# A change to a kernel

A Trainium2 kernel in raw Bass. Each change is traced through the code before it is run; then its result is given, and at the end why.

## The inputs

From the reference program:

~~~python
kernel_name = 'mk_xattn_ffn_d4_seqx_r8_7e9906'
~~~

The reference program's inputs, by name, type and shape:

~~~text
x: float32 [8, 128, 256]
ctx_2048: float32 [8, 128, 256]
L0_xattn_ln_w: float32 [256]
L0_xattn_ln_b: float32 [256]
L0_xattn_wq: float32 [2048, 256]
L0_xattn_wq_scale: float32 []
L0_xattn_q_in_scale: float32 [256]
L0_xattn_wqx: float32 [2048, 256]
L0_xattn_wqx_scale: float32 []
L0_xattn_qx_in_scale: float32 [256]
L0_xattn_wk: float32 [1024, 256]
L0_xattn_wk_scale: float32 []
L0_xattn_k_in_scale: float32 [256]
L0_xattn_wv: float32 [1024, 256]
L0_xattn_wv_scale: float32 []
L0_xattn_v_in_scale: float32 [256]
L0_xattn_w_kv_x: float32 [2048, 256]
L0_xattn_qln_w: float32 [128]
L0_xattn_qln_b: float32 [128]
L0_xattn_kln_w: float32 [128]
L0_xattn_kln_b: float32 [128]
L0_xattn_qxln_w: float32 [128]
L0_xattn_qxln_b: float32 [128]
L0_xattn_kxln_w: float32 [128]
L0_xattn_kxln_b: float32 [128]
L0_xattn_wproj: float32 [256, 4096]
L0_xattn_proj_w_scale: float32 []
L0_xattn_proj_in_scale: float32 []
L0_xattn_proj_smooth: float32 [4096]
L0_ffn_gate_weight: float32 [32, 256]
L0_ffn_gate_up_proj: float32 [32, 192, 256]
L0_ffn_down_proj: float32 [32, 256, 96]
L0_ffn_layer_alpha: float32 []
L1_xattn_q_w: float32 [256, 2048]
L1_xattn_q_b: float32 [2048]
L1_xattn_k_w: float32 [256, 2048]
L1_xattn_k_b: float32 [2048]
L1_xattn_v_w: float32 [256, 2048]
L1_xattn_v_b: float32 [2048]
L1_xattn_ki_w: float32 [256, 2048]
L1_xattn_ki_b: float32 [2048]
L1_xattn_vi_w: float32 [256, 2048]
L1_xattn_vi_b: float32 [2048]
L1_xattn_o_w: float32 [2048, 256]
L1_xattn_o_b: float32 [256]
L1_xattn_nq_s: float32 [2048]
L1_xattn_nkt_s: float32 [2048]
L1_xattn_nki_s: float32 [2048]
L1_ffn_Wr: float32 [256, 8]
L1_ffn_br: float32 [8]
L1_ffn_Wd: float32 [8, 256, 16]
L1_ffn_bd: float32 [8, 16]
L1_ffn_Wu: float32 [8, 16, 256]
L1_ffn_bu: float32 [8, 256]
L2_xattn_Wh: float32 [2, 128, 128]
L2_xattn_wg_w: float32 [256, 256]
L2_xattn_wo_w: float32 [256, 256]
L2_xattn_gn_gamma: float32 [256]
L2_xattn_gn_beta: float32 [256]
L2_ffn_w1: float32 [1024, 256]
L2_ffn_w2: float32 [256, 1024]
L3_xattn_Wq: float32 [256, 2048]
L3_xattn_Wk: float32 [256, 512]
L3_xattn_Wv: float32 [256, 512]
L3_xattn_Wo: float32 [2048, 256]
L3_xattn_q_norm_w: float32 [128]
L3_xattn_k_norm_w: float32 [128]
L3_ffn_gate_w: float32 [8, 256]
L3_ffn_w1: float32 [8, 256, 176]
L3_ffn_w2: float32 [8, 176, 256]
L3_ffn_w3: float32 [8, 256, 176]
L3_ffn_sw1: float32 [256, 176]
L3_ffn_sw2: float32 [176, 256]
L3_ffn_sw3: float32 [256, 176]
~~~

## The kernel

This version passes the check below. Parts that the changes do not touch are left out, as marked.

~~~python
from contextlib import ExitStack, contextmanager
import concourse.bass as bass
import numpy as np
from concourse import mybir
from concourse.alu_op_type import AluOpType as ALU
F32 = mybir.dt.float32
F32R = mybir.dt.float32r
BF16 = mybir.dt.bfloat16
U16 = mybir.dt.uint16
ACT = mybir.ActivationFunctionType
X = mybir.AxisListType.X
P = 128
TILES = 8
D = 256
KC = D // P
BANK = 512
HU = BANK // P
SCALE = float(P) ** -0.5
FP8_MAX = 448.0
FP8_MIN_NORMAL = 2.0 ** -6
ROUND_3_BITS = 1.5 * 2.0 ** 20
ROUND_INT = 1.5 * 2.0 ** 23
EARLY, FIRST_UP = 2, 3
# ... lines 24 to 44 stand in the diff
    return buf[:, bass.ds(t, 1), :].rearrange("p a n -> p (a n)")
def heads(bank):
    return bank[:, :].rearrange("p (h d) -> p h d", d=P)
def along(vec, n):
    return vec.unsqueeze(2).broadcast_to([P, vec.shape[1], n])
VECTORS = {
    "L0_xattn_ln_w": 2, "L0_xattn_ln_b": 2,
    "L0_xattn_q_in_scale": 2, "L0_xattn_qx_in_scale": 2, "L0_xattn_k_in_scale": 2, "L0_xattn_v_in_scale": 2,
    "L0_xattn_qln_w": 1, "L0_xattn_qln_b": 1, "L0_xattn_kln_w": 1, "L0_xattn_kln_b": 1,
    "L0_xattn_qxln_w": 1, "L0_xattn_qxln_b": 1, "L0_xattn_kxln_w": 1, "L0_xattn_kxln_b": 1,
    "L0_xattn_proj_smooth": 32,
    "L1_xattn_q_b": 16, "L1_xattn_ki_b": 16, "L1_xattn_nq_s": 16, "L1_xattn_nki_s": 16,
    "L1_ffn_bd": 1, "L2_xattn_gn_gamma": 2, "L2_xattn_gn_beta": 2,
    "L3_xattn_q_norm_w": 1, "L3_xattn_k_norm_w": 1,
}
SCALARS = ["L0_xattn_wq_scale", "L0_xattn_wqx_scale", "L0_xattn_wk_scale", "L0_xattn_wv_scale",
           "L0_xattn_proj_w_scale", "L0_xattn_proj_in_scale", "L0_ffn_layer_alpha"]
def column_starts():
    at, start = {}, 0
    for name, n in list(VECTORS.items()) + [(s, 1) for s in SCALARS]:
        at[name] = (start, n)
        start += n
    return at, start
COLUMNS, N_COLUMNS = column_starts()
class Resident:
    def __init__(self, mem):
        self.x = mem.sb("x", [TILES, D])
        self.ident = mem.sb("ident", [P])
        self.ones = mem.sb("ones", [P])
        self.minus_half = mem.sb("minus_half", [TILES])
        self.ident16 = mem.sb("ident16", [P], BF16)
        self.stats = mem.sb("token_stats", [TILES, 6])
        self.moments = mem.sb("token_moments", [TILES, 2])
        self.f_var = mem.sb("f_var", [TILES])
# ... lines 79 to 84 stand in the diff
        self.l3_xn_t = self.l3_q_rows = self.l3_squares = None
        self.l0_weights = mem.nc.dram_tensor("l0f_weights", (32, TILES * P), F32, kind="Internal").ap()
        self.l3_weights = mem.nc.dram_tensor("l3f_weights", (9, TILES * P), F32, kind="Internal").ap()
        self.wa = None
        self.wb = mem.sb("weights_b", [8192])
        self.banks = [mem.bank(f"bank{i}") for i in range(8)]
    def col(self, name, i=0, n=1):
        start = COLUMNS[name][0] + i
        return self.cols[:, start:start + n]
def view(region, start, *shape):
    n = int(np.prod(shape))
    part = region[:, start:start + n]
    if len(shape) == 2:
        part = part.rearrange("p (a b) -> p a b", b=shape[1])
    if len(shape) == 3:
        part = part.rearrange("p (a b c) -> p a b c", b=shape[1], c=shape[2])
    return part
def token_moments(v, res, src, tiles):
    v.drain()
    for i, t in enumerate(tiles):
        v.bn_stats(res.stats[:, i, :], tile_of(src, t))
    v.drain()
# ... lines 107 to 109 left out
def march(vts, steps, work):
    last = max(s for _, due in work for s in due)
    for g in range(vts * steps + last):
        for function, due in work:
            for k, s in enumerate(due):
                b, left = divmod(g - s, steps)
                if left == 0 and 0 <= b < vts:
                    function(b, k)
class Steady:
    def __init__(self, mem, name, per_tile, before=0):
        self.sem = mem.sem(name)
        self.per_tile, self.before = per_tile, before
    def at(self, b, count):
        return b * self.per_tile + count - self.before
    def wait(self, eng, value):
        if value > 0:
            eng.wait_ge(self.sem, value)
def layer0_attention(nc, top, res, w, before):
    PASSES, VTS = 2, 2 * TILES
    UNITS = [("k", 0), ("q", 0), ("k", 1), ("q", 1), ("v", 0), ("q", 2), ("v", 1), ("q", 3)]
    STEPS = len(UNITS)
    NORMED = [i for i, unit in enumerate(UNITS) if unit[0] != "v"]
    PLAIN = [i for i, unit in enumerate(UNITS) if unit[0] == "v"]
    QUERY = [i for i, unit in enumerate(UNITS) if unit[0] == "q"]
    NN, NV, NA = len(NORMED), len(PLAIN), len(QUERY)
# ... lines 135 to 141 stand in the diff
        wv = [mem.sb("wv_" + part, [KC, 1024], F32R) for part in ("high", "low")]
        wkx = mem.sb("wkx", [KC, 1024])
        wvx = mem.sb("wvx", [KC, 1024])
        raw_q, raw_p = view(res.wb, 0, KC, 2048), view(res.wb, 4096, 16, D)
        raw_kv = {"k": view(res.wb, 0, KC, 1024), "v": view(res.wb, 2048, KC, 1024)}
        ln_t = mem.sb("ln_t", [KC, TILES * P])
        work = mem.sb("work", [4, BANK])
        rows = work[:, :, :].rearrange("p a (b n) -> p (a b) n", n=D)
        norm_rows = work[:, 0:2, :]
        probs = work[:, 2:4, :]
        q_t = mem.sb("q_t", [BANK])
        k_t = mem.sb("k_t", [2, BANK])
        values = mem.sb("values", [2, BANK])
        probs_t = mem.sb("probs_t", [BANK])
        cat = mem.sb("cat", [2, BANK], F32R)
        squares = mem.sb("squares", [HU, P + 1])
        stepped = mem.sb("stepped", [BANK])
        xq = mem.sb("xq", [2, 3, KC, P], F32R)
        yq16 = mem.sb("yq16", [3 * D], BF16)
        mq16 = mem.sb("mq16", [3 * D], BF16)
        e16 = mem.sb("e16", [BANK], BF16)
# ... lines 163 to 208 left out
        projected = Steady(mem, "l0a_projected", STEPS)
# ... lines 210 to 237 left out
        def bank_of(b, i):
            return proj_bank[(b * STEPS + i) % 3]
        at_norm, at_plain, at_query = NORMED, PLAIN, QUERY
        def later(due, n):
            return [s + n for s in due]
        LAST_X = TILES - 1
        F_TILE = VTS - 1
        F_ROWS_TILE, F_ROWS = VTS - 2, [8, 11, 12]
# ... lines 246 to 248 left out
        def in_tile(tile, function, due):
            def at_step(b, k):
                if b == tile:
                    function(k)
            return at_step, due
# ... lines 254 to 263 left out
        block = mem.ctx.enter_context(nc.Block())
# ... lines 265 to 290 left out
        def _(pe):
# ... lines 292 to 300 left out
            def project(b, i):
                kind, u = UNITS[i]
                core = b >= TILES
                G = b * STEPS + i
                if G >= 3:
                    pb, pi = divmod(G - 3, STEPS)
# ... lines 307 to 384 left out
            def first_up(k):
                if k == 0:
                    norm_done.wait(pe, norm_done.at(VTS - 1, NN))
                    values_done.wait(pe, values_done.at(VTS - 1, NV))
                    turned_out.wait(pe, turned_out.at(VTS - 1, NN))
# ... lines 390 to 398 left out
            march(VTS, STEPS, [(turn_probs, later(at_query, 7)), (score, later(at_query, 4)),
                               (mix, later(at_query, 8)), in_tile(F_TILE, turn_first, F_TURN),
                               in_tile(F_TILE, first_up, F_UP), (project_out, later(at_query, 11)),
                               (turn, later(at_norm, 3)), (project, range(STEPS))])
        @block.vector
        def _(v):
# ... lines 405 to 484 left out
            def quantise(b, i):
                b += 1
                if b == VTS or i >= quant_parts(b):
# ... lines 488 to 512 left out
            def round_mixed(b, a):
# ... lines 514 to 552 left out
            march(VTS, STEPS, [(variance, later(at_norm, 1)), (row_inverse, later(at_query, 5)),
                               (row_max, later(at_query, 4)), (normalise, later(at_norm, 2)),
                               (add_to_x, [at_query[-1] + 11]), (swap_low, later(at_query, 3)),
                               (round_mixed, later(at_query, 8)), (prepare, range(STEPS)), (quantise, [4, 6, 8]),
                               in_tile(KV_TILE, centre_keys, KV_CENTRE), in_tile(KV_TILE, low_kv, KV_LOW),
                               in_tile(Q_TILE, centre_queries, Q_CENTRE),
                               in_tile(EARLY_TILE, quantise_early, EARLY_QUANT),
                               in_tile(F_ROWS_TILE, first_rows, F_ROWS)])
        @block.scalar
        def _(act):
# ... lines 563 to 566 left out
            for t in range(TILES):
                act.wait_ge(rows_turned, t + 1)
                for c in range(KC):
                    done = act.activation(ln_t[:, c, t * P:(t + 1) * P], proj_bank[t % 2][:, c * P:(c + 1) * P],
                                          ACT.Identity, scale=res.col("L0_xattn_ln_w", c), bias=res.col("L0_xattn_ln_b", c))
# ... lines 572 to 601 left out
            def scale_input(b, i):
                b += 1
                if b == VTS or i >= quant_parts(b):
# ... lines 605 to 622 left out
            def keep_turned(b, n):
# ... lines 624 to 626 left out
                if kind == "q":
                    scored.wait(act, scored.at(b, u))
                    act.activation(q_t[:], turn_bank[:], ACT.Identity, scale=q_affine[:, core, 0:1],
                                   bias=q_affine[:, core, 1:2]).then_inc(turned_out.sem, 1)
                else:
                    scored.wait(act, scored.at(b - 1, 2 * u + 2))
                    name = "kln" if core else "kxln"
                    act.activation(k_t[:, u, :], turn_bank[:], ACT.Identity, scale=res.col(f"L0_xattn_{name}_w"),
                                   bias=res.col(f"L0_xattn_{name}_b")).then_inc(turned_out.sem, 1)
            def exponentials(b, a):
# ... lines 637 to 640 left out
                for h in range(HU):
                    done = act.activation(probs[:, a % 2, h * P:(h + 1) * P], score_bank[:, h * P:(h + 1) * P],
                                          ACT.Exp, bias=neg_max[:, a, h:h + 1], accum_out=row_sum[:, a, h:h + 1])
# ... lines 644 to 676 left out
            march(VTS, STEPS, [(exponentials, later(at_query, 5)), (scale_probs, later(at_query, 6)), (scale_input, [1, 3, 7]),
                               (keep_values, later(at_plain, 1)), (keep_turned, later(at_norm, 3)),
                               (prepare, range(STEPS)), (keep_probs, later(at_query, 7)), (square, at_norm),
                               in_tile(KV_TILE, high_kv, KV_HIGH),
                               in_tile(EARLY_TILE, scale_early, EARLY_SCALE),
                               (swap_high, later(at_query, 2)), (swap_out_high, later(at_query, 11)),
                               in_tile(F_TILE, keep_first, F_TURN)])
            act.activation(q_t[:, 0:1], q_t[:, 0:1], ACT.Silu)
        @block.gpsimd
        def _(g):
# ... lines 687 to 696 left out
            def quantise(b, i):
                b += 1
                if b == VTS or i >= quant_parts(b):
                    return
                quant_split.wait(g, quant_split.at(b, i + 1))
                projected.wait(g, projected.at(b - 2, STEPS))
# ... lines 703 to 710 left out
            def rstd(b, n):
                m = b * NN + n
                var_ready.wait(g, m + 1)
                norm_done.wait(g, m - 1)
                g.tensor_tensor(head_rstd[:, m % 2, :], head_var[:, m % 2, :], res.minus_half[:, 0:HU], ALU.pow)\
                 .then_inc(rstd_ready.sem, 1)
            def round_mixed(b, a):
                cat_split.wait(g, cat_split.at(b, a + 1))
                projected_out.wait(g, projected_out.at(b, a - 1))
                round_to(y16[:], m16[:], cat[:, a % 2, :], BANK, mixed_taken.sem).then_inc(cat_done.sem, 1)
            def out_low(p, a, half):
                g.wait_ge(p_high, p * NA + a + 1)
                rows_of = slice(a * HU + 2 * half, a * HU + 2 * half + 2)
                done = g.tensor_tensor(wp[1][:, rows_of, :], raw_p[:, rows_of, :], wp[0][:, rows_of, :].bitcast(F32),
                                       ALU.subtract)
                if half:
                    done.then_inc(p_low, 1)
            def out_low_first(k):
                out_low(0, k // 2, k % 2)
            def out_low_second(k):
                out_low(1, k // 2, k % 2)
            def first_rstd(_):
# ... lines 733 to 739 stand in the diff
class Gate:
    def __init__(self, mem, res, name, n, weights, norm, bank):
        self.res, self.n, self.weights, self.norm, self.bank = res, n, weights, norm, bank
        self.logits = mem.sb(name + "_logits", [TILES, n])
        self.probs = mem.sb(name + "_probs", [TILES, n])
        self.work = [mem.sb(f"{name}_work{i}", [TILES, n]) for i in range(4)]
        self.row = [mem.sb(f"{name}_row{i}", [TILES]) for i in range(2)]
        self.top8 = mem.sb(name + "_top8", [TILES, 8])
        self.bias = None
        self.logits_made = mem.sem(name + "_logits_made")
        self.shifted = mem.sem(name + "_shifted")
        self.exp_done = mem.sem(name + "_exp_done")
    def view(self):
        return self.bank[:, 0:TILES * self.n].rearrange("p (t e) -> p t e", e=self.n)
    def tensor(self, pe):
        for t in range(TILES):
            for c in range(KC):
                mm = pe.matmul(self.view()[:, t, :], self.norm.out[:, c, t * P:(t + 1) * P], self.weights[:, c, :],
                               start=(c == 0), stop=(c == KC - 1))
        mm.then_inc(self.logits_made, 1)
    def scalar(self, a):
        a.wait_ge(self.shifted, 1)
        a.activation(self.probs[:], self.logits[:], ACT.Exp).then_inc(self.exp_done, 1)
    def softmax(self, v, bias=None):
        v.wait_ge(self.logits_made, 1)
        logits = self.view()
        if bias is not None:
            row, number = bias
# ... lines 768 to 806 left out
        v.drain()
        v.tensor_tensor(scratch, first, self.probs[:], ALU.mult)
        v.drain()
        return scratch
def layer0_experts(nc, top, res, w, bias, before):
    E, NCH, INTER = 32, 24, 96
    HALVES, HALF = 2, 4 * P
    NF = HALVES * NCH
    LAG = 10
    DEEP = LAG + 1
    RING = 3
    PIECES = 4
    TAU = 0.05
    ROWS = [2, 3]
    LOGITS, KEPT = [0, 11], [1, 11]
    SHIFT, SHARE, MEMBERS, SCALED, FALLBACK, ACTIVE, SPLIT = ([min(s + 1, 6), s + 12] for s in range(7))
    TURN_WEIGHTS = [8, 19]
    PAIRS = [9, 10]
    NEXT_ROWS, NEXT = [NCH + LAG + 3, NCH + LAG + 4], [NCH + LAG + 5, NCH + LAG + 6]
    LATE = 4
    def once(steps, function):
        def at_step(b, _):
# ... lines 829 to 835 stand in the diff
        weight_t = mem.sb("weight_t", [TILES * P])
        spread = mem.sb("spread", [RING, HALF])
        silu = mem.sb("silu", [2, HALF])
        product = mem.sb("product", [DEEP, HALF])
        hidden = mem.sb("hidden", [2, HALF])
        var = mem.sb("var", [LATE])
        rstd = mem.sb("rstd", [LATE])
        logits = mem.sb("logits", [4, E])
        probs = mem.sb("probs", [4, E])
        member, share, scaled, active = (mem.sb("gate_" + n, [4, E]) for n in ("member", "share", "scaled", "active"))
        row = [mem.sb(f"gate_row{i}", [4]) for i in range(2)]
        top8 = mem.sb("gate_top8", [4, 8])
        weights_out = mem.sem("l0f_weights_out")
        up_loaded = [mem.sem(f"l0f_up_loaded{i}") for i in range(PIECES)]
        var_ready = mem.sem("l0f_var_ready")
        rstd_ready = mem.sem("l0f_rstd_ready")
        rows_ready = mem.sem("l0f_rows_ready")
        rows_turned = mem.sem("l0f_rows_turned")
        xn_ready = mem.sem("l0f_xn_ready")
        logits_made = mem.sem("l0f_logits_made")
        logits_kept = mem.sem("l0f_logits_kept")
        shifted = mem.sem("l0f_shifted")
# ... lines 858 to 875 left out
        block = mem.ctx.enter_context(nc.Block())
# ... lines 877 to 884 left out
        def _(pe):
# ... lines 886 to 950 left out
            march(NF, 1, [(once(LOGITS, gate_logits), [0]), (up_products, [0]), (once(TURN_WEIGHTS, turn_weights), [0]),
# ... lines 952 to 954 left out
            pe.wait_ge(bias.ctx_loaded, 16)
            pe.wait_ge(res.loaded["l1_w_k"], 16)
            for u in range(EARLY_KEYS):
                key_products(pe, res, bias.ctx_pairs[:, 0, :, :], u, res.banks[u]).then_inc(bias.keys_made, 1)
        @block.scalar
        def _(act):
# ... lines 961 to 1003 left out
            march(NF, 1, [(silu_of, [0]), (once(KEPT, keep_logits), [0]), (once(SHIFT, exponentials), [0]),
# ... lines 1005 to 1007 left out
        def _(v):
            def token_rows(tiles):
                for t in tiles:
                    v.tensor_scalar(rows[:, t, :], res.x[:, LATE + t, :], res.moments[:, LATE + t, 0:1], rstd[:, t:t + 1],
# ... lines 1012 to 1108 left out
            def next_rows(p):
# ... lines 1110 to 1112 left out
                for t in (2 * p, 2 * p + 1):
                    v.tensor_scalar(rows[:, t, :], res.x[:, t, :], res.moments[:, t, 0:1], rstd[:, t:t + 1],
                                    ALU.subtract, ALU.mult).then_inc(next_rows_ready, 1)
            v.tensor_scalar(var[:], res.moments[:, LATE:, 1], 1e-5, None, ALU.add).then_inc(var_ready, 1)
            march(NF, 1, [(weigh, [LAG]), (multiply, [0]), (once(SHIFT, shift_logits), [0]),
# ... lines 1118 to 1123 left out
        def _(g):
            g.wait_ge(var_ready, 1)
            g.tensor_tensor(rstd[:], var[:], res.minus_half[:, 0:LATE], ALU.pow).then_inc(rstd_ready, 1)
            g.wait_ge(next_var_ready, 1)
            g.wait_ge(rows_ready, LATE)
            g.tensor_tensor(rstd[:], var[:], res.minus_half[:, 0:LATE], ALU.pow).then_inc(next_rstd_ready, 1)
# ... lines 1130 to 1135 left out
class BiasRows:
    def __init__(self, mem):
        self.rows = {k: mem.sb("bias_" + k, [n])[:, :] for k, n in (("v", 16 * P), ("o", D))}
        self.ctx_pairs = mem.sb("ctx_pairs", [TILES // 2, KC, 2 * P])
        self.loaded = mem.sem("bias_loaded")
        self.ctx_loaded = mem.sem("ctx_pairs_loaded")
        self.keys_made = mem.sem("bias_keys_made")
    def load(self, sp, w):
        sp.dma_start(self.ctx_pairs[:], w["ctx_pairs"]).then_inc(self.ctx_loaded, 16)
        for k, name in (("v", "L1_xattn_vi_b"), ("o", "L1_xattn_o_b")):
            sp.dma_start(self.rows[k], w[name].broadcast_to([P, self.rows[k].shape[1]])).then_inc(self.loaded, 16)
def layer1_attention(nc, top, res, w, bias, before):
    EPS, PAIR = 1e-6, 2 * P
    PAIRS, GROUPS, NU, NA, HALF = TILES // 2, 4, 8, 8, 4 * P
    PERIODS = PAIRS + 1
    STEPS = 24
    KQ_RING, V_RING = 6, 5
    KEYS = [0, 1, 2, 3, 8, 9, 12, 13]
    QUERIES = [4, 5, 6, 7, 10, 11, 14, 15]
    VALUES = [16, 17, 18, 19, 20, 21, 22, 23]
    SCORE = [3 * j for j in range(NA)]
    KEY_SUM, KEY_SPREAD, QUERY_SUM = [16], [19], [18]
    LAST_OUT = SCORE[-1] + 7
    RING = 3
    def later(due, n):
        return [s + n for s in due]
    ring_units = sorted([(s, 1, ("k", u)) for u, s in enumerate(KEYS)] + [(s, 1, ("q", u)) for u, s in enumerate(QUERIES)]
                        + [(s, 1, ("v", u)) for u, s in enumerate(VALUES)]
                        + [(KEY_SUM[0], 0, ("ks", 0)), (KEY_SPREAD[0], 0, ("kb", 0)), (QUERY_SUM[0], 0, ("qs", 0))])
    ring_units = [unit for _, _, unit in ring_units]
    NR = len(ring_units)
    L3_KEYS, L3_TURNED = ([3 * t + i for t in range(TILES)] for i in (0, 5))
    L2_KEYS = [LAST_OUT - 1 + n for n in range(4)]
    F_TILES = TILES - 2
# ... lines 1170 to 1176 stand in the diff
        values = mem.sb("values", [V_RING, 2, BANK])
        work = mem.sb("work", [4, BANK])
        probs, probs_t = work[:, 0:2, :], work[:, 2:4, :]
        rows = work[:, :, :].rearrange("p a (b n) -> p (a b) n", n=D)
        mixed_t = mem.sb("mixed_t", [2, BANK])
        squares = mem.sb("squares", [2, BANK])
        k_total = mem.sb("k_total", [2, PAIR])
        q_total = mem.sb("q_total", [2, PAIR])
        k_spread = view(res.wb, 4880, PAIR)
        diag = view(res.wb, 5136, 2, P)
        norm_w = mem.sb("norm_w", [16])
        k_var = mem.sb("k_var", [2])
        k_rstd = mem.sb("k_rstd", [2])
        q_var = mem.sb("q_var", [2])
        q_rstd = mem.sb("q_rstd", [2])
        q_scale = mem.sb("q_scale", [2, 2])
        neg_max = mem.sb("neg_max", [NA, HU])
        exp_bias = mem.sb("exp_bias", [NA, HU])
        row_sum = mem.sb("row_sum", [NA, HU])
        row_inv = mem.sb("row_inv", [NA, HU])
        l3_squares = view(res.wb, 5392, HU, P + 1)
# ... lines 1198 to 1201 left out
        ctx_t = bias.ctx_pairs
# ... lines 1203 to 1236 left out
        LATE = 4
# ... lines 1238 to 1290 left out
        block = mem.ctx.enter_context(nc.Block())
# ... lines 1292 to 1299 left out
        def _(pe):
# ... lines 1301 to 1435 left out
            march(PERIODS, STEPS, [(score, SCORE), (mix, later(SCORE, 6)), (turn_probs, later(SCORE, 4)),
# ... lines 1437 to 1439 left out
                                   (project_out, later(SCORE, 7)), (project_l2_keys, L2_KEYS),
                                   (once(turn_late), LATE_TURN)])
        @block.vector
        def _(v):
# ... lines 1444 to 1447 left out
            v.wait_ge(bias.loaded, 32)
# ... lines 1449 to 1455 left out
            def keep_heads(kind, buf, p, u):
                if p == PAIRS:
                    return
                if ring_place(p, kind, u) < EARLY_KEYS:
                    v.wait_ge(bias.keys_made, u + 1)
# ... lines 1461 to 1471 left out
            def keep_values(p, u):
# ... lines 1473 to 1479 left out
                v.tensor_tensor(v_slot(p, g, tt), ring_bank(p, "v", u)[:], bias.rows["v"][:, g * BANK:(g + 1) * BANK],
# ... lines 1481 to 1549 left out
            def add_to_x(period, _):
# ... lines 1551 to 1555 left out
                v.tensor_tensor(xt, xt, bias.rows["o"].unsqueeze(1).broadcast_to([P, 2, D]), ALU.add)
# ... lines 1557 to 1571 left out
            march(PERIODS, STEPS, [(row_max, SCORE), (steady_inverse, later(SCORE, 2)), (key_variance, later(KEY_SUM, 0)),
                                   (f_variance, [STEPS - 8]), (f_row, [STEPS - 6 + t for t in range(F_TILES)]),
                                   (make_diag, later(KEY_SUM, 2)), (query_variance, QUERY_SUM),
                                   (query_scale, later(QUERY_SUM, 2)), (keep_keys, KEYS), (keep_queries, QUERIES),
                                   (keep_values, VALUES), (normalise_keys, [20, 21, 22, 23]),
                                   (last_inverse, SCORE), (l3_variance, L3_KEYS), (keep_l3_keys, L3_TURNED),
                                   (normalise_l3_rows, later(L3_KEYS, 1)), (once(late_rows), LATE_ROWS),
                                   (add_to_x, [SCORE[-1] + 8])])
        @block.scalar
        def _(act):
# ... lines 1582 to 1614 left out
            def exponentials(period, j):
# ... lines 1616 to 1621 left out
                for h in range(HU):
                    done = act.activation(probs[:, j % 2, h * P:(h + 1) * P], score_bank[j % 2][:, h * P:(h + 1) * P],
                                          ACT.Exp, scale=q_scale[:, p % 2, tt:tt + 1], bias=exp_bias[:, j, h:h + 1],
# ... lines 1625 to 1646 left out
            march(PERIODS, STEPS, [(keep_mixed, later(SCORE, 6)), (exponentials, SCORE), (keep_probs, later(SCORE, 4)),
# ... lines 1648 to 1651 left out
        def _(g):
# ... lines 1653 to 1699 left out
            march(PERIODS, STEPS, [(steady_scale, later(SCORE, 2)), (last_scale, SCORE), (f_token_rstd, [STEPS - 8]), (key_rstd, later(KEY_SUM, 1)),
                                   (query_rstd, later(QUERY_SUM, 1)), (add_keys, KEYS), (add_queries, QUERIES),
                                   (l3_key_rstd, L3_KEYS)])
def layer3(nc, top, res, w, out):
    EPS = 1e-6
    NA, STEPS = 4, 8
    UNIT = [0, 2, 4, 6]
    NORM = [5]
    E, WIDTH, HALVES, HALF = 8, 176, 2, 4 * P
    TOTAL, RING = (E + 1) * WIDTH, 4
    CHUNKS = [(c, min(P, TOTAL - c)) for c in range(0, TOTAL, P)]
    NCH = len(CHUNKS)
    NF = HALVES * NCH
    SIDE = P // 2
    FIRST_UP = TILES * STEPS - 1
    DOWN, DEEP = 7, 8
    VTS = (FIRST_UP + NF + DOWN) // STEPS + 1
    F_VAR = [(t + 2) * STEPS + 1 for t in range(TILES - 2)] + [65, 69]
    F_ROWS = [(t + 2) * STEPS + 3 for t in range(TILES - 2)] + [66, 70]
    F_TURN = [(t + 2) * STEPS + 4 for t in range(TILES - 2)] + [67, 71]
    LOGITS = [F_TURN[4], 72]
    SHIFT, SHARE, FIRST, SECOND, SPLIT = [53, 72], [54, 73], [55, 73], [56, 74], [57, 74]
    TURN_WEIGHTS = [SPLIT[0] + 1, 75]
    ADD = [FIRST_UP + NCH - 1 + DOWN]
    LAST = NF - DOWN
# ... lines 1725 to 1731 stand in the diff
        q_t = mem.sb("q_t", [2, BANK])
        probs = mem.sb("probs", [2, BANK])
        probs_t = mem.sb("probs_t", [2, BANK])
        mixed_t = mem.sb("mixed_t", [2, BANK])
        stats = mem.sb("stats", [6])
        moments = mem.sb("moments", [2, 2])
        token_var = mem.sb("token_var", [2])
        token_rstd = mem.sb("token_rstd", [2])
        q_var = mem.sb("q_var", [2, HU])
        q_scale = mem.sb("q_scale", [NA, HU])
        neg_max = mem.sb("neg_max", [2, HU])
        exp_bias = mem.sb("exp_bias", [2, HU])
        row_sum = mem.sb("row_sum", [2, HU])
        row_inv = mem.sb("row_inv", [2, HU])
        f_xn_t = mem.sb("f_xn_t", [KC, TILES * P])
        f_rows = mem.sb("f_rows", [2, D])
        f_moments = mem.sb("f_moments", [TILES, 2])
        f_var = mem.sb("f_var", [2])
        f_rstd = mem.sb("f_rstd", [2])
        weight = mem.sb("weight", [4, E + 1])
        weight_t = mem.sb("weight_t", [TILES * P])
# ... lines 1753 to 1824 left out
        def chunk_at(b, k):
            n = b * STEPS + k - FIRST_UP
# ... lines 1827 to 1832 left out
        def once(steps, function):
            def at_step(b, k):
                if b * STEPS + k in steps:
                    function(steps.index(b * STEPS + k))
            return at_step
        every = range(STEPS)
        block = mem.ctx.enter_context(nc.Block())
# ... lines 1840 to 1864 left out
        def _(pe):
# ... lines 1866 to 2009 left out
            march(VTS, STEPS, [(attention(score, 2), later(UNIT, 2)), (attention(turn_probs, 1), later(UNIT, 4)),
                               (attention(turn, 2), later(UNIT, 1)), (attention(mix), later(UNIT, 5)),
                               (attention(project, NA), UNIT), (once(F_TURN, f_turn_rows), every),
                               (once(LOGITS, gate_logits), every), (once(TURN_WEIGHTS, turn_weights), every),
                               (attention(turn_rows), NORM), (attention(project_out), later(UNIT, 6)),
                               (up_products, every), (down_products, later(every, DOWN))])
# ... lines 2016 to 2022 left out
        def _(v):
# ... lines 2024 to 2156 left out
            march(VTS, STEPS, [(attention(row_max), later(UNIT, 2)), (attention(later_queries), later(UNIT, 1)),
# ... lines 2158 to 2161 left out
                               (attention(row_inverse), later(UNIT, 2)),
                               (attention(variance, 1), UNIT), (attention(token_variance), [1]),
                               (attention(token_rows), [3]), (attention(add_to_x), [UNIT[-1] + 7]),
                               (once(F_VAR, f_variance), every), (once(F_ROWS, f_token_rows), every),
                               (multiply, later(every, 1)),
# ... lines 2167 to 2170 left out
        def _(act):
# ... lines 2172 to 2183 left out
            def exponentials(b, a):
# ... lines 2185 to 2187 left out
                for h in range(HU):
                    done = act.activation(probs[:, a % 2, h * P:(h + 1) * P], score_bank[a % 2][:, h * P:(h + 1) * P],
                                          ACT.Exp, scale=q_scale[:, a, h:h + 1], bias=exp_bias[:, a % 2, h:h + 1],
# ... lines 2191 to 2222 left out
            march(VTS, STEPS, [(attention(keep_probs), later(UNIT, 4)), (attention(exponentials), later(UNIT, 2)),
                               (attention(square, 2), UNIT), (once(LOGITS, keep_logits), every),
                               (once(TURN_WEIGHTS, keep_weights), every), (once(F_TURN, keep_f_xn), every),
                               (attention(keep_xn), NORM), (attention(keep_mixed), later(UNIT, 5)),
                               (once(SHIFT, gate_exponentials), every), (silu_of, every)])
        @block.gpsimd
        def _(g):
# ... lines 2230 to 2252 left out
            march(VTS, STEPS, [(attention(scale_probs), later(UNIT, 2)), (attention(query_scale), UNIT),
                               (attention(token_rstd_of), [2]), (once(F_VAR, f_token_rstd), every)])
class TernaryWeights:
    EPS = 1e-5
    def __init__(self, mem, res):
        self.res = res
        self.flat = [res.wa[:, 4096:6144], res.wa[:, 6144:8192]]
        self.ternary = [mem.sb(f"ternary{i}", [2048], BF16) for i in range(2)]
        self.sum = mem.sb("w_sum", [2])
        self.mean = mem.sb("w_mean", [2])
        self.inv_rms = mem.sb("w_inv_rms", [2])
        self.rms = mem.sb("w_rms", [2])
        self.summed = mem.sem("w_summed")
        self.mean_made = mem.sem("w_mean_made")
        self.mean_ready = mem.sem("w_mean_ready")
        self.rms_ready = mem.sem("w_rms_ready")
    def sum_squares(self, act, squares):
        for i, key in enumerate(("l2_w1", "l2_w2")):
            act.wait_ge(self.res.loaded[key], 16)
            if i == 1:
                act.wait_ge(self.summed, 1)
            act.activation(squares, self.flat[i], ACT.Square, accum_out=self.sum[:, i:i + 1]).then_inc(self.summed, 1)
    def add_partitions(self, pe, bank):
        pe.wait_ge(self.summed, 2)
        pe.matmul(bank[:, 0:2], self.res.ones[:], self.sum[:], start=True, stop=True).then_inc(self.mean_made, 1)
    def mean_square(self, v, bank):
        v.wait_ge(self.mean_made, 1)
        v.tensor_scalar(self.mean[:], bank[:, 0:2], 1.0 / (1024 * D), self.EPS, ALU.mult, ALU.max)\
         .then_inc(self.mean_ready, 1)
    def inverse_rms(self, g):
        g.wait_ge(self.mean_ready, 1)
        g.tensor_tensor(self.inv_rms[:], self.mean[:], self.res.minus_half[:, 0:2], ALU.pow).then_inc(self.rms_ready, 1)
    def root(self, v):
        v.wait_ge(self.rms_ready, 1)
        v.reciprocal(self.rms[:], self.inv_rms[:])
    def round(self, eng, scratch, i):
        eng.tensor_scalar(scratch, self.flat[i], self.inv_rms[:, i:i + 1], ROUND_INT, ALU.mult, ALU.add)
        eng.drain()
        eng.tensor_scalar(scratch, scratch, ROUND_INT, 1.0, ALU.subtract, ALU.min)
        eng.drain()
        eng.tensor_scalar(self.ternary[i][:], scratch, -1.0, None, ALU.max)
        eng.drain()
def layer1_adapters_to_layer2(nc, top, res, w, ternary, loads, late_loads):
    E, ANNEALED = 8, 3.0 * (1.0 - 1 / 625)
    GN_EPS = 0.001
    T_EPS, F = 1e-5, 1024
    Q_EPS = 1e-6
    FC = F // P
# ... lines 2301 to 2307 stand in the diff
        rows, xn_t = view(res.wa, 16384, TILES, D), view(res.wa, 22528, KC, TILES * P)
        select = mem.sb("select", [P])
        up_bias = mem.sb("up_bias", [D])
        route_bias = mem.sb("route_bias", [E])
        f_var, f_rstd, LAST = res.f_var, res.f_rstd, slice(TILES - 2, TILES)
        token_var = mem.sb("token_var", [TILES])
        token_rstd = mem.sb("token_rstd", [TILES])
        q_t = mem.sb("q_t", [2, TILES * P])
        values = mem.sb("values", [2, TILES * P])
        mask = mem.sb("mask", [2, P])
        mask_floor = mem.sb("mask_floor", [2, P])
        mixed = view(res.wa, 8192, TILES, D)
        gates_t = mem.sb("gates_t", [KC, TILES * P])
        gated_t = mem.sb("gated_t", [2, KC, WIDE])
        stats = mem.sb("stats", [TILES, 6])
        moments = mem.sb("moments", [TILES, 2])
        var = mem.sb("var", [TILES])
        rstd = mem.sb("rstd", [TILES])
        neg_mean = mem.sb("neg_mean", [TILES])
        offset = mem.sb("offset", [TILES])
        in_rows = view(res.wa, 16384, TILES, D)
        in_var = mem.sb("in_var", [TILES])
# ... lines 2330 to 2349 left out
        cleared = mem.sem("mid_cleared")
# ... lines 2351 to 2417 left out
        w1 = ternary.ternary[0][:, :].rearrange("p (c n) -> p c n", n=F)
        w2 = ternary.ternary[1][:, :].rearrange("p (c n) -> p c n", n=D)
# ... lines 2420 to 2425 left out
        block = mem.ctx.enter_context(nc.Block())
# ... lines 2427 to 2443 left out
        def _(pe):
# ... lines 2445 to 2555 left out
            def scores(p):
                pe.wait_ge(q_kept, p + 1)
                if p == 0:
                    pe.wait_ge(ternary.mean_ready, 1)
# ... lines 2560 to 2684 left out
            ternary.add_partitions(pe, score_bank)
# ... lines 2686 to 2743 left out
        def _(act):
# ... lines 2745 to 2754 left out
            for h in range(HALVES):
                act.wait_ge(down_made, h + 1)
                act.activation(relu[:, h, :], wide_banks[h][:], ACT.Relu, bias=res.col("L1_ffn_bd")).then_inc(relu_done, 1)
# ... lines 2758 to 2765 left out
            ternary.sum_squares(act, squares)
# ... lines 2767 to 2777 left out
            def norm_mix(p):
                act.wait_ge(rstd_ready, p + 1)
                for i in range(2):
                    t = 2 * p + i
                    done = act.activation(mixed[:, t, :], mix_banks[p][:, i * D:(i + 1) * D], ACT.Identity,
                                          bias=offset[:, t:t + 1], scale=rstd[:, t:t + 1])
                done.then_inc(mix_normed, 1)
            def shift(p):
# ... lines 2786 to 2788 left out
                for c in range(KC):
                    done = act.activation(gated_t[:, p % 2, c, :], turn_banks[p % 2][:, c * WIDE:(c + 1) * WIDE], ACT.Identity,
                                          bias=res.col("L2_xattn_gn_beta", c), scale=res.col("L2_xattn_gn_gamma", c))
# ... lines 2792 to 2807 left out
            def scale_act(t):
                act.wait_ge(act_inv_ready, t + 1)
                act.activation(act_rows[t % 4], act_rows[t % 4], ACT.Identity, bias=magic[:],
# ... lines 2811 to 2861 left out
        def _(v):
# ... lines 2863 to 2882 left out
            gate.softmax(v, bias=(route_bias[:], ANNEALED))
# ... lines 2884 to 2890 left out
            for p in range(PAIRS + 1):
# ... lines 2892 to 2895 left out
                if p == 1:
                    ternary.mean_square(v, score_bank)
            ternary.root(v)
            ternary.round(v, squares, 0)
            ternary.round(v, squares, 1)
# ... lines 2901 to 2932 left out
            def round_in(p):
# ... lines 2934 to 2942 left out
                v.tensor_scalar(in_scale[:, pair], in_step[:, pair], ternary.rms[:, 0:1], None, ALU.mult)
# ... lines 2944 to 2950 left out
            def scale_of_act(t):
# ... lines 2952 to 2958 left out
                v.tensor_scalar(act_scale[:, t:t + 1], act_step[:, t:t + 1], ternary.rms[:, 1:2], None, ALU.mult)
# ... lines 2960 to 3019 left out
        def _(g):
# ... lines 3021 to 3030 left out
            ternary.inverse_rms(g)
            for p in range(PAIRS):
                pair = slice(2 * p, 2 * p + 2)
                g.wait_ge(var_ready, p + 1)
                g.tensor_tensor(rstd[:, pair], var[:, pair], res.minus_half[:, pair], ALU.pow)
                g.drain()
                g.tensor_tensor(offset[:, pair], neg_mean[:, pair], rstd[:, pair], ALU.mult)\
# ... lines 3038 to 3059 left out
    part = res.wa if region == "a" else res.wb
    res.place.update({n: view(part, start, *shape) for n, (r, start, shape) in PLACES.items() if r == region})
def loader(res, w, *names):
    def issue(sp):
        for n in names:
            sp.dma_start(res.place[n], w[n]).then_inc(res.loaded[n], 16)
    return issue
def build(nc, w, out, phases):
    with ExitStack() as ctx:
        top = Memory(nc, ctx)
        res = Resident(top)
        res.loaded = {n: top.sem(n + "_loaded") for n in PLACES}
        res.place = {}
        place_all(res, "b")
        res.first_xn_t, res.first_up = view(res.wb, 6400, KC, 4 * P), view(res.wb, 7424, KC, FIRST_UP * P)
        if phases >= 1:
            def expert_loads(sp):
                loader(res, w, "l0_route", "l0_e_gate")(sp)
                sp.dma_start(res.first_up[:], w["l0_e_up"][:, :, 0:FIRST_UP * P]).then_inc(res.first_up_loaded, 16)
            layer0_attention(nc, top, res, w, expert_loads)
        res.wa = top.sb("weights_a", [24576])
        place_all(res, "a")
        res.l2_keys, res.f_rows = view(res.wb, 6144, 2, TILES * P), view(res.wa, 10240, TILES, D)
        res.l3_keys, res.l3_values = view(res.wa, 12288, TILES, BANK), view(res.wa, 18432, TILES, BANK)
        with ExitStack() as two_phases:
            bias = BiasRows(Memory(nc, two_phases))
            def early_loads(sp):
                loader(res, w, "l0_e_down", "l1_w_q", "l1_w_k", "l1_w_v")(sp)
                bias.load(sp, w)
            if phases >= 2:
                layer0_experts(nc, top, res, w, bias, early_loads)
            if phases >= 3:
                layer1_attention(nc, top, res, w, bias,
                                 loader(res, w, "l1_w_o", "l1_f_down", "l1_f_up", "l1_route", "l2_heads"))
        res.l3_squares = top.sb("l3_squares", [HU, P + 1])
        with ExitStack() as three_phases:
            res.l3_xn_t, res.l3_q_rows = view(res.wb, 6400, 2, KC, P), view(res.wb, 6912, 2, BANK)
            ternary = TernaryWeights(Memory(nc, three_phases), res)
            if phases >= 5:
                layer1_adapters_to_layer2(nc, top, res, w, ternary,
                                          loader(res, w, "l2_ctx_t", "l2_w1", "l2_w2", "l2_gate", "l2_decay", "l2_out"),
                                          [loader(res, w, *names) for names in (("l3_e_gate_up",), ("l3_w_o",),
# ... lines 3102 to 3107 stand in the diff
        matrix = np.concatenate([matrix, np.zeros((short, matrix.shape[1]), matrix.dtype)])
    return matrix.reshape(-1, P, matrix.shape[1]).transpose(1, 0, 2)
def pad_rows(matrix):
    return np.concatenate([matrix, np.zeros((P - matrix.shape[0], matrix.shape[1]), matrix.dtype)])
def selector(n, width):
    return np.tile(np.repeat(np.eye(n, dtype=np.float32), width, axis=1), (3, 1))
def lay_out(i):
    a = {}
    a["x"] = i["x"].transpose(1, 0, 2)
    a["ident"] = np.eye(P, dtype=np.float32)
    a["rank"] = np.broadcast_to(np.arange(32, 0, -1, dtype=np.float32), (P, 32))
    a["ctx_t"] = i["ctx_2048"].reshape(TILES, P, KC, P).transpose(0, 3, 2, 1)
    a["columns"] = np.concatenate([i[n].reshape(-1, P).T for n in VECTORS]
                                  + [np.broadcast_to(i[n].reshape(1, 1), (P, 1)) for n in SCALARS], axis=1)
    a["ctx_pairs"] = i["ctx_2048"].reshape(TILES // 2, 2 * P, KC, P).transpose(3, 0, 2, 1)
    a["l0_w_k"] = by_partition(i["L0_xattn_wk"].T)
    a["l0_w_v"] = by_partition(i["L0_xattn_wv"].T)
    a["l0_w_q"] = by_partition(i["L0_xattn_wq"].T)
    a["l0_w_qx"] = by_partition(i["L0_xattn_wqx"].T)
    a["l0_w_kx"], a["l0_w_vx"] = (by_partition(half.T) for half in np.split(i["L0_xattn_w_kv_x"], 2))
    proj = by_partition(i["L0_xattn_wproj"].T)
    a["l0_w_proj"], a["l0_w_proj_x"] = proj[:, :16], proj[:, 16:]
# ... lines 3130 to 3182 left out
~~~

## The check

Each version is built for the chip and then run in the instruction-level simulator with its race detector on. The run must end, and the outputs must be finite and agree with the reference within bounds. A version can fail by a data race, a semaphore race, a deadlock, NaN or inf, wrong values, a read of memory that it has not written, or a refusal by the build. The simulator fills memory that was never written with NaN and refuses most reads of bytes that still belong to an earlier tile.

## Change 1, to the kernel above

~~~diff
--- before.py
+++ after.py
@@ -24,21 +24,24 @@
 EARLY_KEYS = 3
 EARLY_QUERIES = 2
 class Memory:
-    def __init__(self, nc, ctx, phase="all"):
-        self.nc, self.ctx, self.phase = nc, ctx, phase
+    def __init__(self, nc, ctx, phase="all", given_back=()):
+        self.nc, self.ctx, self.phase, self.given_back = nc, ctx, phase, given_back
     def sb(self, name, shape, dtype=F32):
         return self.ctx.enter_context(self.nc.sbuf_tensor(f"{self.phase}_{name}", [P] + list(shape), dtype))
     def bank(self, name):
         return self.ctx.enter_context(self.nc.psum_tensor(name, [P, BANK], F32))
     def sem(self, name):
-        return self.nc.alloc_semaphore(name=name)
+        num = next(n for n in self.nc.free_semaphores if n not in self.given_back)
+        return self.nc.alloc_semaphore(name=name, num=num)
 @contextmanager
-def phase_memory(nc, name):
+def phase_memory(nc, name, given_back):
     held = nc.snapshot_sems()
     with ExitStack() as ctx:
-        yield Memory(nc, ctx, name)
-    nc.clear_and_free_semaphores(nc.allocated_since(held))
-    nc.all_engine_barrier()
+        yield Memory(nc, ctx, name, given_back)
+    used = nc.allocated_since(held)
+    assert not set(used) & set(given_back)
+    given_back[:] = used
+    nc.clear_and_free_semaphores(used)
 def tile_of(buf, t):
     if isinstance(t, int):
         return buf[:, t, :]
@@ -79,6 +82,7 @@
         self.f_rstd = mem.sb("f_rstd", [TILES])
         self.rank = mem.sb("rank", [32])
         self.cols = mem.sb("cols", [N_COLUMNS])
+        self.given_back = []
         self.first_xn_t = self.first_up = None
         self.first_up_loaded = mem.sem("first_up_loaded")
         self.first_up_made = mem.sem("first_up_made")
@@ -135,7 +139,7 @@
     BATCH = 4
     WHICH = {"q": 0, "k": 1, "v": 2}
     EPS = 1e-5
-    with phase_memory(nc, "l0a") as mem:
+    with phase_memory(nc, "l0a", res.given_back) as mem:
         wq = [mem.sb("wq_" + part, [KC, 2048], F32R) for part in ("high", "low")]
         wp = [mem.sb("wp_" + part, [16, D], F32R) for part in ("high", "low")]
         wk = [mem.sb("wk_" + part, [KC, 1024], F32R) for part in ("high", "low")]
@@ -733,7 +737,7 @@
                 g.wait_ge(f_var_ready, 1)
                 g.tensor_tensor(f_rstd[:], f_var[:], res.minus_half[:, 0:4], ALU.pow).then_inc(f_rstd_ready, 1)
             quantise(-1, 0)
-            march(VTS, STEPS, [(round_mixed, later(at_query, 9)), in_tile(F_ROWS_TILE, first_rstd, F_ROWS[0:1]), (rstd, later(at_norm, 1)),
+            march(VTS, STEPS, [(round_mixed, later(at_query, 9)), (rstd, later(at_norm, 1)), in_tile(F_ROWS_TILE, first_rstd, F_ROWS[0:1]),
                                in_tile(0, out_low_first, OUT_LOW), (quantise, [4, 6, 8]),
                                in_tile(EARLY_TILE, quantise_early, EARLY_QUANT),
                                in_tile(LAST_X, out_low_second, later(OUT_LOW, QUERY[0] + 11))])
@@ -829,7 +833,7 @@
             if b in steps:
                 function(steps.index(b))
         return at_step
-    with phase_memory(nc, "l0f") as mem:
+    with phase_memory(nc, "l0f", res.given_back) as mem:
         xn_t = [res.first_xn_t, mem.sb("xn_t", [KC, HALF])]
         rows = mem.sb("rows", [LATE, D])
         weight = mem.sb("weight", [4, E])
@@ -1170,7 +1174,7 @@
     last_units = [unit for _, unit in sorted([(s, ("k3", t)) for t, s in enumerate(L3_KEYS)]
                                              + [(s, ("t3", t)) for t, s in enumerate(L3_TURNED)]
                                              + [(s, ("k2", n)) for n, s in enumerate(L2_KEYS)])]
-    with phase_memory(nc, "l1a") as mem:
+    with phase_memory(nc, "l1a", res.given_back) as mem:
         xn_t = [res.first_xn_t, mem.sb("xn_t", [KC, 4 * P])]
         k_t = view(res.wa, 0, KQ_RING, HU, PAIR)
         q_t = view(res.wa, KQ_RING * HU * PAIR, KQ_RING, HU, PAIR)
@@ -1725,7 +1729,7 @@
     LAST_TILES = [(0, 1), (2, 3)]
     def later(due, n):
         return [s + n for s in due]
-    with phase_memory(nc, "l3a") as mem:
+    with phase_memory(nc, "l3a", res.given_back) as mem:
         keys, values = res.l3_keys, res.l3_values
         rows = mem.sb("rows", [2, D])
         xn_t, q_rows, squares = res.l3_xn_t, res.l3_q_rows, res.l3_squares
@@ -2301,7 +2305,7 @@
     HALVES, HALF, PAIRS, WIDE = 2, 4 * P, TILES // 2, 2 * P
     NEXT_MOMENTS, NEXT_ROWS, NEXT_XN, NEXT_KEEP = 3, 4, 5, 7
     NEXT_TURN, NEXT_PROJECT, NEXT_QUERIES = 6, [7, 11], 9
-    with phase_memory(nc, "mid") as mem:
+    with phase_memory(nc, "mid", res.given_back) as mem:
         f_xn_t, f_rows, k_t = view(res.wb, 0, KC, TILES * P), res.f_rows, res.l2_keys
         relu, hidden, weight_t = (view(res.wb, start, HALVES, HALF) for start in (5120, 2048, 3072))
         squares = res.wa[:, 8192:10240]
@@ -3102,6 +3106,7 @@
                                                                                 ("l3_w_q", "l3_route"), ("l3_e_down",))])
         if phases >= 7:
             layer3(nc, top, res, w, out)
+        nc.all_engine_barrier()
 def by_partition(matrix):
     short = -matrix.shape[0] % P
     if short:
~~~

### Trace

1. The diff, in order.
 - `Memory` gains `given_back`, defaulting to `()`, and `sem` now takes the first number of `nc.free_semaphores` that is not in `self.given_back`.
 - `phase_memory` passes the list on, asserts that `used` and `given_back` are disjoint, stores `used` in it, clears and frees, and no longer issues `nc.all_engine_barrier()`.
 - `Resident` gains `self.given_back = []`.
 - Five phases (`l0a`, `l0f`, `l1a`, `l3a`, `mid`) pass `res.given_back`.
 - In the GpSimd `march` of layer 0, `rstd` moves before `first_rstd`.
 - `build` ends with one `nc.all_engine_barrier()`.

2. The GpSimd reorder first: can it deadlock? `NORMED` is [0, 1, 2, 3, 5, 7], so `later(at_norm, 1)` is [1, 2, 3, 4, 6, 8]. `F_ROWS[0:1]` is [8], in tile `VTS - 2` = 14. The only step where the two meet is g = 14*8 + 8 = 120, with n = 5 and m = 14*6 + 5 = 89. `rstd` then waits for `var_ready` 90 and `norm_done` 88.
 On VectorE, `variance` is the first entry of its march, with the same steps, so the increment for m = 89 comes at g = 120 ahead of `first_rows`, the last entry. `normalise` is due at [2, 3, 4, 5, 7, 9], so units up to n = 4 are normalised by g = 119, which gives 89 done, at least 88.
 Both waits of `rstd` are therefore met before VectorE reaches the point that raises `f_var_ready`. The new order follows the producer's order. The writes go to different places, `head_rstd` and `f_rstd`, and no read between them changes. At other steps only one of the two runs. No cycle appears.

3. What did the removed barrier order? The old sequence was: the `ExitStack` unwinds (the `nc.Block()` entered last is left first), semaphores are cleared and freed, all engines meet. The barrier held every engine back until the clear was done. SBUF reuse rests on what leaving the Block does, since the old barrier came after the clear and the clear itself already needed all waits of the phase finished. That join is unprinted, but the old version needed it in the same place before the clear.

4. Are phase semaphores safe without the barrier? Take `l0a` then `l0f`. At the end of `l0a`, `given_back[:] = used` holds all of the l0a numbers. The slice assignment mutates the one list `res.given_back`, which each phase `Memory` holds by reference. In `l0f`, `mem.sem` skips every l0a number. At the end of `l0f` the list becomes l0f's numbers. `l1a` may then take l0a numbers, whose clear was issued a whole phase earlier, with the join at the end of the l0f Block in between. The same holds for `mid` and `l3a`. For numbers taken inside `phase_memory` the scheme closes, by `if n not in self.given_back`.

5. Which semaphores are allocated outside `phase_memory`? Every `Memory(` call has to be listed.
 - `top = Memory(nc, ctx)`: its printed semaphores (`Resident`, `res.loaded`) are made before any clear. Safe.
 - `bias = BiasRows(Memory(nc, two_phases))`: made after `layer0_attention(...)` has returned, so after the l0a clear was emitted.
 - `ternary = TernaryWeights(Memory(nc, three_phases), res)`: made after `layer1_attention(...)`, so after the l1a clear.
 The last two pass no `given_back`, so `self.given_back` is `()` and the filter drops nothing. `bias_loaded`, `ctx_pairs_loaded` and `bias_keys_made` take the first three free numbers, which may be l0a numbers just cleared. The four `w_*` semaphores of `TernaryWeights` may take l1a numbers likewise.

6. Does the assertion catch it? `held = nc.snapshot_sems()` in `l0f` runs after `BiasRows` exists, so the bias numbers are not in `allocated_since(held)`. `used` contains only numbers picked with the filter, and the assertion holds. It cannot report this case.

7. Is the use ordered with the clear by something else? Run it: the l0a Block ends, some engine executes the clear, and with no barrier SP proceeds into the l0f Block. `early_loads(sp)` issues four loads, then `bias.load`: `sp.dma_start(self.ctx_pairs[:], ...).then_inc(self.ctx_loaded, 16)` and two DMAs for `loaded`. Nothing printed makes SP wait for the clearing engine between the two. The four loads raise `res.loaded[...]` and wait for nothing. If SP itself did the clear it would be ordered, but which engine does is not printed.
 The Trainium skill describes the engines as independent, each with its own stream, synchronised only through semaphores. A DMA that raises `ctx_loaded` by 16 before or during the clear may lose the increment, and `pe.wait_ge(bias.ctx_loaded, 16)` would then hang. In ordinary timing the clear is early and the roughly 2 µs DMA is late, so the value would usually survive; the lack of order remains.

8. The same for `TernaryWeights`: `w_summed` is raised by ScalarE in `sum_squares`, in the phase directly after the l1a clear. That comes later in its phase, and left-out waits may order it. The bias case is the earlier and more exposed one.

9. Does the free list put cleared numbers first? Its order is not printed. If freed numbers go to the tail, fresh ones are picked and no overlap arises while they last. If they go to the head, or the list is sorted, the overlap is certain. The filter is only needed early on if recycled numbers come up first, which fits the second reading. Whether `clear_and_free_semaphores` joins engines by itself is also unprinted; the barrier that used to follow it suggests that it does not.

10. Space: a phase now cannot take its predecessor's numbers, so two phases' semaphores plus the resident ones must fit 256 less the reserved ones. The printed parts of the phases name a few dozen at most; the total cannot be formed. The final barrier adds only a join at the end.

11. Weighing: the reorder is harmless and the phase-to-phase scheme is sound. The hole is the two helper objects whose `Memory` has the empty default: three bias semaphores can reuse just-cleared numbers, and SP's DMA increments are not ordered with that clear. The forecast is a semaphore race at the start of the expert phase, conditional on the free list offering recycled numbers first.

Verdict before the run: it fails with a semaphore race (chance of passing: 36 in 100).

### Result

The version failed with a semaphore race.

~~~text
SemaphoreRace: SP (I-7961) increments semaphore 128:ctx_pairs_loaded from 0 to 16 but is not ordered after Pool (I-7949), which cleared it: on hardware the increment may land before that and be discarded.
~~~

## Trying a fix

Steps 5 and 7 found it: semaphore 128, `ctx_pairs_loaded`, is one of the unfiltered bias numbers; Pool's I-7949 is the clear and SP's I-7961 the unordered increment. Steps 5 and 7 point at the `BiasRows` call; both helper `Memory` calls, `TernaryWeights` included, are given `res.given_back`; the barrier can stay out.

~~~diff
--- before.py
+++ after.py
@@ -3087,5 +3087,5 @@
         res.l3_keys, res.l3_values = view(res.wa, 12288, TILES, BANK), view(res.wa, 18432, TILES, BANK)
         with ExitStack() as two_phases:
-            bias = BiasRows(Memory(nc, two_phases))
+            bias = BiasRows(Memory(nc, two_phases, given_back=res.given_back))
             def early_loads(sp):
                 loader(res, w, "l0_e_down", "l1_w_q", "l1_w_k", "l1_w_v")(sp)
@@ -3099,5 +3099,5 @@
         with ExitStack() as three_phases:
             res.l3_xn_t, res.l3_q_rows = view(res.wb, 6400, 2, KC, P), view(res.wb, 6912, 2, BANK)
-            ternary = TernaryWeights(Memory(nc, three_phases), res)
+            ternary = TernaryWeights(Memory(nc, three_phases, given_back=res.given_back), res)
             if phases >= 5:
                 layer1_adapters_to_layer2(nc, top, res, w, ternary,
~~~

Both helpers now skip the numbers of the phase just cleared, so any recycled number they take was cleared a phase earlier, with a Block's join likely in between. The keyword keeps the tile prefix `all`. Seven long-lived semaphores may now take other numbers, which raises the peak count slightly; the total cannot be formed from the printed lines. A second race hidden behind this one is possible, but passing is likely. Chance of passing: 87 in 100.

The patched version passed the check.

The run confirms that the bias site is cured: its semaphores skip the numbers just cleared, with no order added and the barrier still absent. The `TernaryWeights` hunk was tested by no run alone, and the patched version was not run on a chip. "raises the peak count slightly" can hold only for the numbers held and barred together; as many semaphores are held as before, only under other numbers. The Block's join is guessed, as the forecast's "likely" says.

## Why change 1 failed

The message gives the deciding rule: an increment must be ordered after the clear of its semaphore, or it may be discarded. The Trainium skill's architecture overview shows why the order must be made explicitly: engines are independent and synchronise only through semaphores. Before the change, `nc.all_engine_barrier()` after the clear held every engine back. A chip could be harmed: with the increment lost, `pe.wait_ge(bias.ctx_loaded, 16)` would never be met.

The trace in hindsight. The forecast was right. Steps 5 and 7 decided it. Step 9's doubt on the free list is settled: a just-cleared number was handed out again at once. Step 7's doubt on the clearing engine is settled as Pool, and step 9's on a join inside `clear_and_free_semaphores`: none orders SP after Pool. Steps 3 and 4 rest on the unprinted join when the Block is left, step 8 on left-out waits before ScalarE's increment. Step 8's second site was not reported by the run; the patched version passes it the list as well.

To carry over. When a barrier after a semaphore clear is replaced by a list of numbers to avoid, list every allocator that takes a number after a clear, helper objects outside the phase scope included. Check that each is given the list, or that something else orders its increments after the clear, and that the engines are joined before a number leaves the list.
